# Graph attention layers, multi-head self-attention and mixture-of-experts feed-forward on 1250 nodes

A Trainium2 kernel in raw Bass, and a series of changes to it. Each change is traced through the code, then its result is given.

The kernel gives each engine its own stream and orders the streams with counted semaphores and with `leave`/`enter` phase boundaries. It first turns the edge list into a count matrix: the vector engine fills four rotating one-hot slots in `ohd` and `ohs`, and the tensor engine multiplies them into PSUM, block by block, paced by `oh_ready` and `oh_free`. Beside that, the scalar engine computes the first layer norm's statistics, and weights are loaded through two staging slots and split into a high and a low part by the scalar and pool engines (`w_in0`, `w_in1`, `w_hi`, `w_lo`). Two graph-attention layers, a multi-head attention layer and eight experts follow. Many buffers share SBUF bytes, and the phase boundaries and counted semaphores keep their uses apart.

## The inputs

The reference program's inputs, by name, type and shape:

~~~text
x: float32 [1250, 768]
src: int32 [41250]
dst: int32 [41250]
L0_gnn_W1: float32 [768, 768]
L0_gnn_att_src1: float32 [768]
L0_gnn_att_dst1: float32 [768]
L0_gnn_b1: float32 [768]
L0_gnn_W2: float32 [768, 768]
L0_gnn_att_src2: float32 [768]
L0_gnn_att_dst2: float32 [768]
L0_gnn_b2: float32 [768]
L0_ffn_Wqkv: float32 [768, 2304]
L0_ffn_Wproj: float32 [768, 768]
L0_ffn_Wrouter: float32 [768, 8]
L0_ffn_W1: float32 [8, 768, 384]
L0_ffn_W2: float32 [8, 384, 768]
L0_ffn_ln1_g: float32 [768]
L0_ffn_ln1_b: float32 [768]
L0_ffn_ln2_g: float32 [768]
L0_ffn_ln2_b: float32 [768]
~~~

## The kernel

This version passes the check below. Parts that the changes do not touch are left out, as marked.

~~~python
import numpy as np
import concourse.bass as bass
from concourse import mybir
from contextlib import ExitStack
N = 1250
P = 125
T = N // P
D = 768
KD = D // 128
HALF = D // 2
EDGES = 41250
H = 12
HD = D // H
NE = 8
FF = 384
KF = FF // 128
EPS = 1e-5
SLOPE = 0.2
FAR = 1e30
CHUNKS = [(0, 418), (418, 416), (834, 416)]
GQ = 250
NG = N // GQ
UNITS = NG * T // 2
RING = 5
LAG = 3
BANK = 512
EROWS = -(-EDGES // 128)
LEAD = 3
ECOLS = LEAD + 3 * 128
ALL_STEPS = 1 + LEAD + EROWS + (-(1 + LEAD + EROWS)) % 8
STRIDE = 32
NEAR_STEPS = 40
WINDOW = NEAR_STEPS - 1
class Order:
    def __init__(self, eng, sem):
        self.eng, self.sem, self.base, self.turn, self.n = eng, sem, 0, 0, 0
    def did(self, ins):
        ins.then_inc(self.sem, 1)
        self.n += 1
    def wait(self):
        self.eng.wait_ge(self.sem, self.turn + (self.base + self.n))
    def loop(self, i, per):
        self.base, self.n, self.turn, self.per = self.base + self.n, 0, i * per, per
    def end(self, turns):
        assert self.n == self.per, (self.n, self.per)
        self.base, self.n, self.turn = self.base + turns * self.per, 0, 0
def build(nc, x, src, dst, gw1, gas1, gad1, gb1, gw2, gas2, gad2, gb2,
          wqkv, wproj, wrouter, w1, w2, ln1g, ln1b, ln2g, ln2b, out):
    f32, f32r, bf16, f16 = mybir.dt.float32, mybir.dt.float32r, mybir.dt.bfloat16, mybir.dt.float16
    i32, u32, u16 = mybir.dt.int32, mybir.dt.uint32, mybir.dt.uint16
    ALU, ACT, AX = mybir.AluOpType, mybir.ActivationFunctionType, mybir.AxisListType
    size = {f32: 4, f32r: 4, bf16: 2, f16: 2, i32: 4, u32: 4, u16: 2}
    ds = bass.ds
    hid_d = nc.dram_tensor("hid_d", (N, D), f32).ap()
    x1_d = nc.dram_tensor("x1_d", (N, D), f32).ap()
    xa_d = nc.dram_tensor("xa_d", (N, D), f32).ap()
    xn_d = nc.dram_tensor("xn_d", (N, D), f32).ap()
    base = (nc.sbuf_base + 63) // 64 * 64
    top = [0]
    def put(name, shape, dt, at=None):
        n = int(np.prod(shape[1:])) * size[dt]
        n = (n + 31) // 32 * 32
        if at is None:
            at = top[0]
            top[0] += n
        put.end = at + n
        assert base + put.end <= nc.sbuf_usable_end, (name, put.end)
        return nc.alloc_sbuf_tensor_at(name, shape, dt, offset=base + at)
# ... lines 69 to 81 left out
    FREE = top[0]
    att = put("att", [P, 2, D], f32)
    brow = put("brow", [P, D], f32)
    WAT = top[0]
# ... lines 86 to 88 left out
    HLO = top[0]
# ... lines 90 to 94 left out
    LAT = top[0]
    lg2 = put("lg2", [P, 2, N], f32)
    cand = put("cand", [P, N], bf16)
    tin = put("tin", [P, 2, D], f32)
    wst = put("wst", [128, 2, D], f32)
    PTAT = top[0]
    pthi = put("pthi", [P, 2, N], f32r)
    ptlo = put("ptlo", [P, 2, N], f32r)
    txhi = put("txhi", [128, 2, D - 18], f32r, at=PTAT)
    txlo = put("txlo", [128, 2, D - 18], f32r, at=put.end)
    xres = put("xres", [P, 2, D], f32, at=WAT)
    xab = put("xab", [P, 2, D], f32, at=put.end)
    xnb = put("xnb", [P, 2, D], f32, at=put.end)
    lnrow = put("lnrow", [P, 2, D], f32, at=put.end)
    ohs = put("ohs", [128, 4, N], f16, at=LAT)
    ohd = put("ohd", [128, 4, P], f16, at=PTAT)
    iota = put("iota", [128, N], f16, at=put.end)
    edge = put("edge", [128, 2, ECOLS], f32, at=put.end)
    selfc = put("selfc", [128, T], f32, at=put.end)
    eraw = put("eraw", [128, 2, 3, 128], i32, at=put.end)
    efl = put("efl", [128, 2, 3, 128], f32, at=put.end)
    lohi = put("lohi", [128, 2, ECOLS], f32, at=put.end)
    viol = put("viol", [128, 4], f32, at=put.end)
    GRAPH_TOP = top[0]
    XT = FREE
    xthi = put("xthi", [128, KD, N], f32r, at=XT)
    xtlo = put("xtlo", [128, KD, N], f32r, at=put.end)
    VAT = put.end
    val = put("val", [P, H // 2, T, 128], f32, at=VAT)
    HEADS = put.end
    outt = put("outt", [128, H // 2, T * 128], f32, at=VAT)
# ... lines 126 to 182 left out
    with ctx:
        ps = ctx.enter_context(nc.psum_tensor("ps", [128, 8 * BANK], f32))
        sems = {}
        def sem(name):
            if name not in sems:
                sems[name] = ctx.enter_context(nc.semaphore(name))
            return sems[name]
        def bank(b, rows=128, cols=BANK):
            return ps[0:rows, b * BANK:b * BANK + cols]
        def two(b, rows, cols):
            return ps[0:rows, b * BANK:(b + 2) * BANK].rearrange("p (a c) -> p a c", a=2)[:, :, 0:cols]
        def halves(ap):
            return ap.rearrange("p (a c) -> p a c", a=2)
        ENGINES = ("tensor", "vector", "scalar", "gpsimd", "sync")
        def alone(eng):
            eng.sem_inc(sem("passed"), 1)
        def leave(eng, name):
            eng.drain().then_inc(sem(f"left_{name}"), 1)
        def enter(eng, name, phase, others=ENGINES):
            for o in others:
                if o != name:
                    eng.wait_ge(sem(f"left_{o}"), phase)
        def three(pe, o, lhi, llo, rhi, rlo, start, stop):
            pe.matmul(o, lhi, rhi, start=start, stop=False)
            pe.matmul(o, llo, rhi, start=False, stop=False)
            return pe.matmul(o, lhi, rlo, start=False, stop=stop)
        def load_split_sp(sp, n, dram, stage):
            for k in range(KD):
                if k >= 2:
                    sp.wait_ge(sem("w_lo"), KD * n + k - 1)
                sp.dma_start(stage[:, k % 2, :], dram[k * 128:(k + 1) * 128, :]).then_inc(sem(f"w_in{k % 2}"), 16)
        def split_act(act, n, stage, hi, chunks=range(KD)):
            for k in chunks:
                act.wait_ge(sem(f"w_in{k % 2}"), 16 * (KD // 2 * n + k // 2 + 1))
                act.activation(hi[:, k, :], stage[:, k % 2, :], ACT.Copy).then_inc(sem("w_hi"), 1)
        def split_pool(pool, n, stage, hi, lo, chunks=range(KD)):
            for k in chunks:
                pool.wait_ge(sem("w_hi"), KD * n + k + 1)
                pool.tensor_tensor(lo[:, k, :], stage[:, k % 2, :], hi[:, k, :].bitcast(f32), ALU.subtract)\
                    .then_inc(sem("w_lo"), 1)
# ... lines 223 to 251 left out
        def gemm_hi(act, n, hi, t, u):
            act.wait_ge(sem("tile_raw"), t + (T * n + 3))
            act.wait_ge(sem("tile_y"), t + (T * n + 1))
            act.activation(halves(hi[:, u, :]), two(2 * u, 128, 3 * P), ACT.Copy).then_inc(sem("tile_hi"), 1)
        def gemm_lo(dve, n, hi, lo, t, u):
            dve.wait_ge(sem("tile_hi"), t + (T * n + 1))
            dve.tensor_tensor(halves(lo[:, u, :]), two(2 * u, 128, 3 * P), halves(hi[:, u, :]).bitcast(f32),
                              ALU.subtract).then_inc(sem("tile_lo"), 1)
# ... lines 260 to 277 left out
        def scores_act(act, n, i, u):
            t = 2 * i + u
            act.wait_ge(sem("tile_y"), t + (T * n + 3))
            act.activation(halves(hhi[:, ds(t, 1), :].rearrange("p o d -> p (o d)")), two(4 + 2 * u, P, HALF), ACT.Copy)\
                .then_inc(sem("tile_yhi"), 1)
        def h_phase_dve(dve, n):
# ... lines 284 to 291 left out
            scores_dve(dve, n, T // 2 - 1, 1)
        def h_phase_act(act, n, row=None):
            row = row or (lambda t, u: None)
            row(0, 0)
# ... lines 296 to 314 left out
        def agg_pe(pe, n):
# ... lines 316 to 343 left out
            sums(T - 1, 1)
        def agg_pool(pool, n, extra=None):
            pool.wait_ge(sem("agg_esb"), 2 * n + 2)
            def candidates(t):
                pool.wait_ge(sem("agg_maxed"), t + (T * n + 1))
                alone(pool)
                pool.tensor_tensor(cand[:, :], esb[:, :], far[:, ds(t, 1), :].rearrange("p o n -> p (o n)"),
                                   ALU.subtract).then_inc(sem("agg_cand"), 1)
# ... lines 352 to 357 left out
            if extra:
                with pool.Fori(0, (T - 4) // 2) as i:
                    for v in range(2):
                        extra(2 * i + (4 + v), v)
        def agg_steps(eng, step, order=None, per=0):
            for k in range(3):
                step(k, k)
# ... lines 365 to 371 left out
            for k in range(T - 3, T + 3):
                step(k, k)
        def agg_act(act, n, extra=None):
            act.wait_ge(sem("agg_esb_raw"), n + 1)
            act.activation(halves(esb[:, 0:1000]), two(0, P, 500), ACT.Copy).then_inc(sem("agg_esb"), 1)
            act.activation(esb[:, 1000:N], bank(2, P, 250), ACT.Copy).then_inc(sem("agg_esb"), 1)
            act.wait_ge(sem("agg_esb"), 2 * n + 2)
            def sloped(t, u):
                act.wait_ge(sem("agg_raw"), t + (T * n + 1))
                act.activation(lg2[:, u, :], esb[:, :], ACT.Identity, scale=SLOPE, bias=ed02[:, ds(t, 1)])\
                    .then_inc(sem("agg_sl"), 1)
            def exponential(t, u):
                act.wait_ge(sem("agg_l"), t + (T * n + 1))
                act.activation(lg2[:, u, :], lg2[:, u, :], ACT.Exp, bias=zsum[:, u, 0:1]).then_inc(sem("agg_e"), 1)
            def higher(t, u):
                act.wait_ge(sem("agg_raw"), t + (T * n + 3))
                act.wait_ge(sem("agg_sum"), t + (T * n + 1))
                act.activation(halves(pthi[:, u, 0:1000]), two(0, P, 500), ACT.Copy).then_inc(sem("agg_hi"), 1)
                act.activation(pthi[:, u, 1000:N], bank(2, P, 250), ACT.Copy).then_inc(sem("agg_hi"), 1)
            def step(s, k):
                u = k % 2
# ... lines 393 to 414 left out
            def leaky(t, u):
                dve.wait_ge(sem("agg_sl"), t + (T * n + 1))
                dve.wait_ge(sem("agg_m"), t + (T * n + 1))
                dve.scalar_tensor_tensor(lg2[:, u, :], esb[:, :], ed[:, ds(t, 1)], lg2[:, u, :], ALU.add, ALU.max)\
                    .then_inc(sem("agg_l"), 1)
            def weigh(t, u):
                dve.wait_ge(sem("agg_e"), t + (T * n + 1))
                dve.scalar_tensor_tensor(lg2[:, u, :], lg2[:, u, :], 1.0,
                                         cnt[:, ds(t, 1), :].rearrange("p o n -> p (o n)"), ALU.mult, ALU.mult,
                                         accum_out=wsum[:, ds(t, 1)]).then_inc(sem("agg_w"), 1)
            def lower(t, u):
                dve.wait_ge(sem("agg_hi"), 2 * t + (2 * T * n + 2))
                dve.tensor_tensor(halves(ptlo[:, u, 0:1000]), two(0, P, 500), halves(pthi[:, u, 0:1000]).bitcast(f32), ALU.subtract)
                dve.tensor_tensor(ptlo[:, u, 1000:N], bank(2, P, 250), pthi[:, u, 1000:N].bitcast(f32), ALU.subtract)\
                    .then_inc(sem("agg_lo"), 1)
            def ending(t, u):
                order.did(dve.reciprocal(zsum[:, u, 5:6], wsum[:, ds(t, 1)]))
                dve.wait_ge(sem("agg_sum"), t + (T * n + 3))
                order.wait()
                finish(t, u)
# ... lines 435 to 458 left out
        PAIR = 2 * UNITS
        ROUGH_AT = (6, 8, 10, 12, 13, 15, 17, 18, 20, 21)
        MAXIMA_AT, SET_M_AT, SPLIT_AT, SET_K_AT, SET_Q_AT, SPLIT_QK_AT = 22, 23, 2, 3, 7, 9
        def place(e, j):
            n = UNITS * e + j
            return n % 3, 2 if n < 2 else 3
        def by_pool(j):
            return j % 5 in (0, 4)
        def wait_lo(eng, p, e, j):
            n = UNITS * e + j
            pool = by_pool(j)
            each = sum(by_pool(k) == pool for k in range(PAIR))
            count = sum(by_pool(k) == pool for k in range(n + 1)) - sum(by_pool(k) == pool for k in range(n + 1, 0))
            eng.wait_ge(sem("pr_lo_pool" if pool else "pr_lo"), each * p + (count + 3))
        def attention_pe(pe):
            pe.sem_inc(sem("pv"), PV0)
            def project(p, between=None, ahead=None):
                pe.wait_ge(sem("wq_lo"), p + 2)
                if not isinstance(p, int):
# ... lines 478 to 521 left out
            def weighted(p, e, j):
# ... lines 523 to 536 left out
                last.then_inc(sem("pv"), 1)
            def start(p, e, between=lambda j: None):
                pe.wait_ge(sem("m_set"), 4 * p + (2 * e + 2))
                pe.wait_ge(sem("qk_split"), 2 * p + (e + 1))
# ... lines 541 to 552 left out
            def tail(p, e):
                for j in range(UNITS - LAG, UNITS):
                    weighted(p, e, j)
# ... lines 556 to 574 left out
        def attention_act(act):
            def split_qk(p):
                act.wait_ge(sem("wq_in"), 32 * p + 32)
                if not isinstance(p, int):
                    act.wait_ge(sem("qk_raw"), 6 * p)
                act.activation(wqhi[:, :, :, :].rearrange("p m k c -> p (m k c)"),
                               wqst[:, :, :, :].rearrange("p m k c -> p (m k c)"), ACT.Copy).then_inc(sem("wq_hi"), 1)
            def set_raw(p, chunks=range(6)):
                if not isinstance(p, int) and chunks[0] == 0:
                    act.wait_ge(sem("qk_split"), 2 * p)
                for j in chunks:
                    m, c = j // 3, j % 3
                    at, n = CHUNKS[c]
                    act.wait_ge(sem("qk_raw"), 6 * p + (j + 1))
                    act.activation(raw[:, m, at:at + n], bank(c, 128, n), ACT.Copy).then_inc(sem("raw_set"), 1)
            def set_k(p, e):
                r = 64 * e
                act.wait_ge(sem("raw_set"), 6 * p + 6)
                act.wait_ge(sem("q_hi"), 2 * p + e + 1)
                act.activation(kst[64 - r:128 - r, e, :], raw[r:r + 64, 1, :], ACT.Copy).then_inc(sem("kst_set"), 1)
            def set_q(p, e):
                r = 64 * e
                act.activation(q2[r:r + 64, e, :], qst[r:r + 64, e, :].bitcast(f32), ACT.Copy).then_inc(sem("q2_set"), 1)
            def set_m(p, e):
                r = 64 * (1 - e)
                act.wait_ge(sem("m_raw"), 2 * p + e + 1)
                act.activation(halves(q2[r:r + 1, e, 0:1000]), two(0, 1, 500), ACT.Copy).then_inc(sem("m_set"), 1)
                act.activation(q2[r:r + 1, e, 1000:N], bank(2, 1, 250), ACT.Copy).then_inc(sem("m_set"), 1)
            def exps(p, e, between):
                for j in range(UNITS):
# ... lines 605 to 643 left out
        def attention_dve(dve, order):
# ... lines 645 to 664 left out
            def maximum(p, e, t):
                dve.wait_ge(sem("rough"), 20 * p + (10 * e + t + 1))
                dve.tensor_reduce(mcol[:, e, t:t + 1], ps[0:P, 0:N], AX.X, ALU.max, negate=True).then_inc(sem("max"), 1)
            def outputs(p, e, g):
# ... lines 669 to 675 left out
                dve.tensor_tensor(outt[64 * e:64 * e + HD, ds(p, 1), g * GQ:(g + 1) * GQ].rearrange("c o q -> c (o q)"),
                                  ps[0:HD, b:b + GQ], rz[:, slot, :], ALU.mult).then_inc(sem("o_row"), 1)
            def head(p, e, other):
                for j in range(UNITS):
# ... lines 680 to 691 left out
            def pair(p, last):
                head(p, 0, (p, 1))
                head(p, 1, None if last else (p + 1, 0))
# ... lines 695 to 703 left out
        def experts_pe(pe):
            def expert(e):
                pe.wait_ge(sem("w1_lo"), e + 2)
                for c, (at, n) in enumerate(CHUNKS):
                    for f in range(KF):
                        j = KF * c + f
                        pe.wait_ge(sem("gelu"), 9 * e + (j + 1))
                        for k in range(KD):
                            last = three(pe, bank(j % 3, 128, n), w1hi[:, k, f * 128:(f + 1) * 128],
                                         w1lo[:, k, f * 128:(f + 1) * 128], yhi[:, k, at:at + n],
                                         ylo[:, k, at:at + n], k == 0, k == KD - 1)
                        last.then_inc(sem("hid"), 1)
                pe.wait_ge(sem("w2_lo"), e + 2)
                for t in range(T):
                    u = t % 2
                    c = next(c for c, (at, n) in enumerate(CHUNKS) if (t + 1) * P <= at + n)
                    pe.wait_ge(sem("ht"), 9 * e + KF * (c + 1))
                    pe.wait_ge(sem("added"), T * e + (t + 1))
                    for h in range(2):
                        for f in range(KF):
                            last = three(pe, bank(3 + 2 * u + h, P, HALF), hthi[:, f, t * P:(t + 1) * P],
                                         htlo[:, f, t * P:(t + 1) * P], w2hi[:, f, h * HALF:(h + 1) * HALF],
                                         w2lo[:, f, h * HALF:(h + 1) * HALF], f == 0, f == KF - 1)
                    last.then_inc(sem("ey"), 1)
            with pe.Fori(0, NE) as e:
                expert(e)
        block = ctx.enter_context(nc.Block())
        x_t = x.rearrange("(t p) d -> p t d", p=P)
        bcast = lambda v: v.rearrange("(o d) -> o d", o=1).broadcast_to([P, D])
        PH_EDGES, PH_H1, PH_G1, PH_H2, PH_G2, PH_V, PH_ATT, PH_O, PH_T, PH_R = range(1, 11)
        @block.sync
        def _(sp):
            sp.wait_ge(sem("eraw_clear"), 1)
            for a, e in ((0, src), (1, dst)):
                sp.dma_start(eraw[:, a, 0:2, :], e[0:256 * 128].rearrange("(c p k) -> p c k", c=2, p=128)).then_inc(sem("edges_in"), 16)
                full = EDGES // 128 - 256
                sp.dma_start(eraw[0:full, a, 2, :], e[256 * 128:(256 + full) * 128].rearrange("(p k) -> p k", p=full)).then_inc(sem("edges_in"), 16)
                sp.dma_start(eraw[full:full + 1, a, 2, 0:EDGES % 128],
                             e[(256 + full) * 128:EDGES].rearrange("(p k) -> p k", p=1)).then_inc(sem("edges_in"), 16)
            load_split_sp(sp, 0, gw1, wst)
            for g in range(2):
                sp.dma_start(xall[:, 5 * g:5 * g + 5, :], x_t[:, 5 * g:5 * g + 5, :]).then_inc(sem(f"x_in{g}"), 16)
            sp.dma_start(att[:, 0, :], bcast(gas1)).then_inc(sem("att_in"), 16)
            sp.dma_start(att[:, 1, :], bcast(gad1)).then_inc(sem("att_in"), 16)
            sp.dma_start(brow[:, :], bcast(gb1)).then_inc(sem("brow_in"), 16)
            leave(sp, "sync")
            leave(sp, "sync")
            enter(sp, "sync", PH_H1, ("tensor", "vector", "scalar"))
            sp.dma_start(att[:, 0, :], bcast(gas2)).then_inc(sem("att_in"), 16)
            sp.dma_start(att[:, 1, :], bcast(gad2)).then_inc(sem("att_in"), 16)
            sp.sem_inc(sem("g1_out0"), 16)
            sp.sem_inc(sem("g1_out1"), 16)
            with sp.Fori(0, T // 2) as i:
                for u in range(2):
                    sp.wait_ge(sem("g1_row"), 2 * i + u + 1)
                    sp.dma_start(hid_d.rearrange("(t p) d -> p t d", p=P)[:, ds(2 * i + u, 1), :], tin[:, u, :])\
                        .then_inc(sem(f"g1_out{u}"), 16)
            load_split_sp(sp, 1, gw2, wst)
            for u in range(2):
                sp.wait_ge(sem(f"g1_out{u}"), 16 * (T // 2 + 1))
# ... lines 764 to 796 left out
            def load_qk(p):
                sp.wait_ge(sem("wq_lo"), p + 1)
                for m in range(2):
                    sp.dma_start(wqst[:, m, :, :], wqkv.rearrange("(k r) c -> r k c", r=128)[:, :, ds(m * D + p * 128, 128)])\
                        .then_inc(sem("wq_in"), 16)
# ... lines 802 to 819 left out
            def load_w1(e):
                sp.wait_ge(sem("w1_lo"), e + 1)
                sp.dma_start(w1st[:, :, :], w1.rearrange("e (k r) f -> e r k f", r=128)[ds(e, 1), :, :, :]
                             .rearrange("o r k f -> (o r) k f")).then_inc(sem("w1_in"), 16)
            def load_w2(e):
                sp.wait_ge(sem("w2_lo"), e + 1)
                sp.dma_start(w2st[:, :, :], w2.rearrange("e (k r) f -> e r k f", r=128)[ds(e, 1), :, :, :]
                             .rearrange("o r k f -> (o r) k f")).then_inc(sem("w2_in"), 16)
# ... lines 828 to 841 left out
        def _(pool):
# ... lines 843 to 846 left out
            order.did(pool.memset(edge[:, :, :], -1.0))
            order.did(pool.iota(iota[:, :], [[1, N]], base=0, channel_multiplier=0, allow_small_or_imprecise_dtypes=True))
            order.did(pool.iota(selfc[:, :], [[P, T]], base=0, channel_multiplier=1, allow_small_or_imprecise_dtypes=True))
            for j in range(T):
                start = 0 if j == 0 else STRIDE * (j - 1) + WINDOW
                end = STRIDE * j + WINDOW if j < T - 1 else ECOLS
                if start < end:
                    order.did(pool.memset(lohi[:, 0, start:end], float(P * j)))
                start, end = STRIDE * j, (STRIDE * (j + 1) if j < T - 1 else ECOLS)
                order.did(pool.memset(lohi[:, 1, start:end], float(P * (j + 1))))
            order.wait()
            order.did(pool.affine_select(out=ident[:, :], in_=ident[:, :], compare_op=ALU.not_equal, fill=1.0,
                                         base=0, pattern=[[-1, 128]], channel_multiplier=1))
            order.wait()
            pool.sem_inc(sem("consts"), 1)
            split_pool(pool, 0, wst, whi, wlo)
            leave(pool, "gpsimd")
            leave(pool, "gpsimd")
            enter(pool, "gpsimd", PH_H1, ("tensor", "vector", "scalar"))
            agg_pool(pool, 0, None)
            split_pool(pool, 1, wst, whi, wlo)
            leave(pool, "gpsimd")
            leave(pool, "gpsimd")
            enter(pool, "gpsimd", PH_H2)
            def affine(t, u):
                pool.wait_ge(sem("xn_normed"), t + 1)
                pool.tensor_tensor(xnb[:, u, :], xnb[:, u, :], lnrow[:, 0, :], ALU.mult).then_inc(sem("xn_scaled"), 1)
                pool.wait_ge(sem("xn_scaled"), t + 1)
                pool.tensor_tensor(xnb[:, u, :], xnb[:, u, :], lnrow[:, 1, :], ALU.add).then_inc(sem("xn_row"), 1)
            pool.wait_ge(sem("lnrow_in"), 32)
            agg_pool(pool, 1, affine)
# ... lines 878 to 904 left out
            def split_qk(p):
                pool.wait_ge(sem("wq_hi"), p + 1)
                pool.tensor_tensor(wqlo[:, :, :, :], wqst[:, :, :, :], wqhi[:, :, :, :].bitcast(f32), ALU.subtract)\
                    .then_inc(sem("wq_lo"), 1)
            def set_v(p, e, part):
# ... lines 910 to 914 left out
                else:
                    pool.wait_ge(sem("v_hi"), 2 * p + (e + 1))
                    alone(pool)
                    pool.tensor_tensor(vlo[:, e, :, :], values, vhi[:, e, :, 0:HD].bitcast(f32), ALU.subtract)\
                        .then_inc(sem("v_set"), 1)
            def head(p, e, steps):
                for j in range(UNITS):
                    if by_pool(j):
# ... lines 923 to 941 left out
            def second(t, u, i):
# ... lines 943 to 945 left out
                alone(pool)
                pool.tensor_tensor(xt_, xt_, row2[:, 0, :], ALU.mult).then_inc(sem("n2_scaled"), 1)
                pool.wait_ge(sem(f"x1r_in{u}"), 16 * i + 16)
                alone(pool)
                pool.tensor_tensor(at_, at_, x1in[:, u, :], ALU.add).then_inc(sem("x1r_free"), 1)
                pool.wait_ge(sem("n2_scaled"), t + 1)
                alone(pool)
                pool.tensor_tensor(xt_, xt_, row2[:, 1, :], ALU.add).then_inc(sem("n2_row"), 1)
            with pool.Fori(0, T // 2) as i:
                second(2 * i, 0, i)
# ... lines 956 to 960 left out
            def split_w(n, e, st, hi, lo):
                pool.wait_ge(sem(f"{n}_hi"), e + 1)
                pool.tensor_tensor(lo[:, :, :], st[:, :, :], hi[:, :, :].bitcast(f32), ALU.subtract)\
                    .then_inc(sem(f"{n}_lo"), 1)
            split_w("w1", 0, w1st, w1hi, w1lo)
            leave(pool, "gpsimd")
            enter(pool, "gpsimd", PH_T, ("tensor", "vector", "scalar"))
            pool.iota(iota8[:, :], [[1, NE]], base=0, channel_multiplier=0, allow_small_or_imprecise_dtypes=True)\
                .then_inc(sem("iota8"), 1)
            leave(pool, "gpsimd")
            with pool.Fori(0, NE - 1) as e:
                split_w("w2", e, w2st, w2hi, w2lo)
                split_w("w1", e + 1, w1st, w1hi, w1lo)
            split_w("w2", NE - 1, w2st, w2hi, w2lo)
        @block.tensor
        def _(pe):
            pe.wait_ge(sem("consts"), 1)
            pe.wait_ge(sem("edges_f"), 1)
            for a in range(2):
                for c in range(3):
                    last = pe.transpose(ps[:, a * BANK + c * 128:a * BANK + (c + 1) * 128], efl[:, a, c, :], ident[:, :])
            last.then_inc(sem("edges_t"), 1)
            pe.wait_ge(sem("viol"), 1)
            pe.matmul(ps[0:1, 2 * BANK:2 * BANK + 1], viol[:, 0:1], viol[:, 1:2], start=True, stop=True).then_inc(sem("viol_sum"), 1)
            pe.wait_ge(sem("flag"), 1)
            spread = pe.value_load(flag[0:1, 0:1], min_val=0, max_val=1)
            pe.sem_inc(sem("oh_free"), 8)
            pe.sem_inc(sem("block_read"), 2)
            pe.sem_inc(sem("tile_raw"), 2)
            pe.sem_inc(sem("tile_y"), 2)
            pe.sem_inc(sem("agg_raw"), 2)
            pe.sem_inc(sem("agg_sum"), 2)
            def count_edges(steps):
                turns = steps // 8
                with pe.Fori(0, T // 2) as jj:
                    for v in range(2):
                        pe.wait_ge(sem("block_read"), 2 * jj + v + 1)
                        def turn(r, first, last):
                            for u in range(8):
                                pe.wait_ge(sem("oh_ready"), (2 * jj + v) * steps + r * 8 + (u + 1))
                                for c, (a, b) in enumerate(((0, 512), (512, 1024), (1024, N))):
                                    mm = pe.matmul(ps[0:P, (3 * v + c) * BANK:(3 * v + c) * BANK + b - a],
                                                   ohd[:, u % 4, :], ohs[:, u % 4, a:b],
                                                   start=first and u == 0, stop=last and u == 7)
                                mm.then_inc(sem("oh_free"), 1)
                        turn(0, True, False)
                        with pe.Fori(1, turns - 1) as r:
                            turn(r, False, False)
                        turn(turns - 1, False, True)
                        pe.wait_ge(sem("oh_free"), (2 * jj + v + 1) * steps + 8)
                        pe.sem_inc(sem("block_done"), 1)
            with pe.If(spread == 0):
                count_edges(NEAR_STEPS)
            with pe.Else():
                count_edges(ALL_STEPS)
            leave(pe, "tensor")
            enter(pe, "tensor", PH_EDGES)
            def ready_x(t, u):
                pe.wait_ge(sem("h1_row"), t + 1)
            pe.wait_ge(sem("w_lo"), KD * 1)
            gemm_pe(pe, 0, lambda t, u: tin[:, u, :], ready_x, txhi, txlo, whi, wlo)
            leave(pe, "tensor")
            enter(pe, "tensor", PH_H1, ("vector", "scalar"))
            agg_pe(pe, 0)
            leave(pe, "tensor")
            enter(pe, "tensor", PH_G1)
            pe.wait_ge(sem("w_lo"), KD * 2)
            def slot_ready(m):
                def ready(t, u):
                    pe.wait_ge(sem(f"tile_in{u}"), 8 * t + (8 * T * m + 16 - 8 * u))
                return ready
# ... lines 1032 to 1057 left out
            pe.wait_ge(sem("wr_split"), 1)
            for c, (at, n) in enumerate(CHUNKS):
                for k in range(KD):
                    last = three(pe, bank(c, NE, n), wrhi[:, k, :], wrlo[:, k, :], yhi[:, k, at:at + n],
                                 ylo[:, k, at:at + n], k == 0, k == KD - 1)
                last.then_inc(sem("logt_raw"), 1)
            pe.wait_ge(sem("logt"), 3)
            for t in range(T):
                last = pe.transpose(ps[0:P, 3 * BANK + t * NE:3 * BANK + (t + 1) * NE], logt[:, t * P:(t + 1) * P], ident[0:NE, 0:NE])
            last.then_inc(sem("logit_raw"), 1)
            leave(pe, "tensor")
            enter(pe, "tensor", PH_R, ("vector", "scalar"))
            experts_pe(pe)
        @block.scalar
        def _(act):
            split_act(act, 0, wst, whi)
            for t in range(T):
                act.wait_ge(sem(f"x_in{t // 5}"), 16)
                if t:
                    act.wait_ge(sem("ln_sum"), t)
                act.activation(esb[:, 0:D], xall[:, t, :], ACT.Copy, accum_out=lnc[:, t, 0:1]).then_inc(sem("ln_sum"), 1)
            act.wait_ge(sem("ln_sum"), T)
            act.activation(lnc[:, :, 1:2], lnc[:, :, 0:1], ACT.Copy, scale=-1.0 / D).then_inc(sem("ln_mean"), 1)
            act.wait_ge(sem("ln_mean"), 1)
            for t in range(T):
                act.activation(xall[:, t, :], xall[:, t, :], ACT.Identity, bias=lnc[:, t, 1:2]).then_inc(sem("ln_cen"), 1)
            act.wait_ge(sem("ln_cen"), T)
            for t in range(T):
                if t:
                    act.wait_ge(sem("ln_sq"), t)
                act.activation(esb[:, 0:D], xall[:, t, :], ACT.Square, accum_out=lnc[:, t, 2:3]).then_inc(sem("ln_sq"), 1)
            act.wait_ge(sem("ln_sq"), T)
            act.wait_ge(sem("eps"), 1)
            act.activation(lnc[:, :, 4:5], lnc[:, :, 2:3], ACT.Sqrt, scale=1.0 / D, bias=viol[0:P, 3:4])\
                .then_inc(sem("ln_sqrt"), 1)
            with act.Fori(0, T // 2) as jj:
                for v in range(2):
                    act.wait_ge(sem("block_done"), 2 * jj + v + 1)
                    got = ps[0:P, 3 * v * BANK:3 * v * BANK + N]
                    act.activation(cnt[:, ds(2 * jj + v, 1), :].rearrange("p o n -> p (o n)"), got, ACT.Copy)
                    act.activation(far[:, ds(2 * jj + v, 1), :].rearrange("p o n -> p (o n)"), got, ACT.Relu,
                                   scale=-FAR, bias=viol[0:P, 2:3]).then_inc(sem("block_read"), 1)
            act.wait_ge(sem("ln_rstd"), 1)
            leave(act, "scalar")
            enter(act, "scalar", PH_EDGES, ("vector",))
            def normed(t, u):
                act.wait_ge(sem("tile_raw"), t + 1)
                act.activation(tin[:, u, :], xall[:, ds(t, 1), :].rearrange("p o d -> p (o d)"), ACT.Copy,
                               scale=lnc[:, ds(t, 1), 5:6].rearrange("p o c -> p (o c)")).then_inc(sem("h1_row"), 1)
            h_phase_act(act, 0, normed)
            leave(act, "scalar")
            enter(act, "scalar", PH_H1, ("tensor", "vector"))
            agg_act(act, 0, None)
            split_act(act, 1, wst, whi)
            leave(act, "scalar")
# ... lines 1113 to 1116 left out
            def norms(s, k):
                a, b = 0 <= k - 2 < T, 0 <= k - 3 < T
                u, v = k % 2, (k - 3) % 2
                if a:
                    act.wait_ge(sem("var_a"), s - 1)
                    act.activation(stat[:, u, 1:2], stat[:, u, 1:2], ACT.Sqrt).then_inc(sem("root_a"), 1)
                if b:
                    act.wait_ge(sem("var_b"), s - 2)
                    act.activation(stat[:, v, 5:6], stat[:, v, 5:6], ACT.Sqrt).then_inc(sem("root_b"), 1)
                if a:
                    act.wait_ge(sem("rstd_a"), s - 1)
# ... lines 1128 to 1139 left out
            def v_hi(t, u):
                act.wait_ge(sem("v_copied"), t + 1)
                gemm_hi(act, 2, vxhi, t, u)
            def v_out(t, u):
                act.wait_ge(sem("tile_y"), t + (2 * T + 3))
                act.activation(val[:, :, ds(t, 1), :].rearrange("p (a r) o c -> p a r (o c)", a=2),
                               two(4 + 2 * u, P, HALF).rearrange("p a (r c) -> p a r c", c=128), ACT.Copy)\
                    .then_inc(sem("tile_yfree"), 1)
# ... lines 1148 to 1161 left out
            def norm2(t, u):
                act.wait_ge(sem("var_c"), t + 1)
                act.activation(stat[:, u, 1:2], stat[:, u, 1:2], ACT.Sqrt).then_inc(sem("root_c"), 1)
                act.wait_ge(sem("rstd_c"), t + 1)
                act.activation(xn2[:, ds(t, 1), :].rearrange("p o d -> p (o d)"),
                               acc[:, ds(t, 1), :].rearrange("p o d -> p (o d)"), ACT.Identity,
                               scale=stat[:, u, 2:3], bias=stat[:, u, 3:4]).then_inc(sem("n2_normed"), 1)
            def o_hi(t, u):
                act.wait_ge(sem("tile_y"), t + (3 * T + 1))
                act.activation(oxhi[:, u, :].rearrange("p (k c) -> p k c", k=KD), outt[:, :, ds(t * P, P)], ACT.Copy)\
                    .then_inc(sem("tile_hi"), 1)
# ... lines 1173 to 1190 left out
            def split_w(n, e, st, hi):
                act.wait_ge(sem(f"{n}_in"), 16 * e + 16)
                act.activation(hi[:, :, :].rearrange("p k c -> p (k c)"), st[:, :, :].rearrange("p k c -> p (k c)"), ACT.Copy)\
                    .then_inc(sem(f"{n}_hi"), 1)
# ... lines 1195 to 1197 left out
            act.wait_ge(sem("wr_in"), 16)
            act.activation(wrhi[:, :, :], wrst[:, :, :], ACT.Copy).then_inc(sem("wr_hi"), 1)
            for c, (at, n) in enumerate(CHUNKS):
                act.wait_ge(sem("logt_raw"), c + 1)
                act.activation(logt[:, at:at + n], bank(c, NE, n), ACT.Copy).then_inc(sem("logt"), 1)
            act.wait_ge(sem("gap"), 1)
            act.activation(gcol[:, :, 1:2], gcol[:, :, 0:1], ACT.Exp).then_inc(sem("gap_exp"), 1)
# ... lines 1205 to 1219 left out
                expert(e, True)
            expert(NE - 1, False)
        @block.vector
        def _(dve):
            order = Order(dve, sem("dve_order"))
            dve.sem_inc(sem("tile_lo"), 2)
            dve.sem_inc(sem("tile_yfree"), 2)
            dve.sem_inc(sem("agg_lo"), 1)
            dve.sem_inc(sem("agg_read"), 2)
            dve.sem_inc(sem("agg_maxed"), 1)
            dve.wait_ge(sem("consts"), 1)
            dve.wait_ge(sem("edges_in"), 96)
            dve.tensor_copy(efl[:, :, :, :], eraw[:, :, :, :]).then_inc(sem("edges_f"), 1)
            order.did(dve.memset(viol[:, 1:2], 1.0))
            order.did(dve.memset(viol[:, 2:3], FAR))
            dve.memset(viol[:, 3:4], EPS).then_inc(sem("eps"), 1)
            dve.wait_ge(sem("edges_t"), 1)
            order.did(dve.tensor_copy(edge[:, :, LEAD:ECOLS], two(0, 128, 384)))
            order.wait()
            d_ = edge[:, 1, :]
            order.did(dve.tensor_tensor(lohi[:, 0, :], d_, lohi[:, 0, :], ALU.is_lt))
            order.did(dve.tensor_tensor(lohi[:, 1, :], d_, lohi[:, 1, :], ALU.is_ge))
            order.wait()
            order.did(dve.tensor_tensor(lohi[:, 0, :], lohi[:, 0, :], lohi[:, 1, :], ALU.add))
            order.wait()
            dve.scalar_tensor_tensor(lohi[:, 1, :], d_, 0.0, lohi[:, 0, :], ALU.is_ge, ALU.mult, accum_out=viol[:, 0:1])\
                .then_inc(sem("viol"), 1)
            dve.wait_ge(sem("viol_sum"), 1)
            dve.tensor_scalar(flag[0:1, 0:1], ps[0:1, 2 * BANK:2 * BANK + 1], 0.0, None, ALU.is_gt).then_inc(sem("flag"), 1)
            dve.wait_ge(sem("flag"), 1)
            spread = dve.value_load(flag[0:1, 0:1], min_val=0, max_val=1)
            def one_hots(steps, stride):
                turns = steps // 8
                with dve.Fori(0, T) as j:
                    def turn(r, first):
                        for u in range(8):
                            dve.wait_ge(sem("oh_free"), j * steps + r * 8 + (u + 5))
                            if first and u == 0:
                                s_col = d_col = selfc[:, ds(j, 1)]
                            else:
                                q = j * stride + r * 8 + (u - 1)
                                s_col, d_col = edge[:, 0, ds(q, 1)], edge[:, 1, ds(q, 1)]
                            dve.tensor_scalar(ohd[:, u % 4, :], iota[:, ds(j * P, P)], d_col, None, ALU.is_equal)
                            dve.tensor_scalar(ohs[:, u % 4, :], iota[:, :], s_col, None, ALU.is_equal)\
                                .then_inc(sem("oh_ready"), 1)
                    turn(0, True)
                    with dve.Fori(1, turns) as r:
                        turn(r, False)
            with dve.If(spread == 0):
                one_hots(NEAR_STEPS, STRIDE)
            with dve.Else():
                one_hots(ALL_STEPS, 0)
            dve.wait_ge(sem("ln_sqrt"), 1)
            dve.reciprocal(lnc[:, :, 5:6], lnc[:, :, 4:5]).then_inc(sem("ln_rstd"), 1)
            leave(dve, "vector")
            dve.wait_ge(sem("att_in"), 32)
            h_phase_dve(dve, 0)
            diag_dve(dve, 0)
            leave(dve, "vector")
# ... lines 1279 to 1281 left out
            def finish1(t, u):
# ... lines 1283 to 1286 left out
                dve.sem_inc(sem("agg_read"), 1)
                dve.tensor_scalar(tin[:, u, :], tin[:, u, :], 0.0, None, ALU.max).then_inc(sem("g1_row"), 1)
            nothing = lambda s, k: None
            agg_dve(dve, order, 0, 4, nothing, finish1, nothing)
# ... lines 1291 to 1299 left out
            def moments(row, u, c, v):
# ... lines 1301 to 1305 left out
                order.wait()
                dve.tensor_scalar(stat[:, u, c + 1:c + 2], stat[:, u, c + 1:c + 2], EPS, None, ALU.add).then_inc(sem(f"var_{v}"), 1)
            def inverse(t, u, c, v):
                dve.wait_ge(sem(f"root_{v}"), t + 1)
                order.did(dve.reciprocal(stat[:, u, c + 2:c + 3], stat[:, u, c + 1:c + 2]))
                order.wait()
                dve.scalar_tensor_tensor(stat[:, u, c + 3:c + 4], stat[:, u, c:c + 1], -1.0, stat[:, u, c + 2:c + 3],
                                         ALU.mult, ALU.mult).then_inc(sem(f"rstd_{v}"), 1)
            def finish2(t, u):
                dve.wait_ge(sem(f"x1_out{u}"), 8 * t + (16 - 8 * u))
# ... lines 1316 to 1325 left out
            def before2(s, k):
                if 0 <= k - 3 < T:
                    dve.wait_ge(sem("xa_row"), s - 3 + 1)
                    moments(xab[:, (k - 3) % 2, :], (k - 3) % 2, 4, "b")
            def after2(s, k):
                if 0 <= k - 2 < T:
                    inverse(s - 2, k % 2, 0, "a")
                if 0 <= k - 3 < T:
                    inverse(s - 3, (k - 3) % 2, 4, "b")
# ... lines 1335 to 1421 left out
            def expert(e, last):
# ... lines 1423 to 1432 left out
                for t in range(T):
                    dve.wait_ge(sem("ey"), T * e + (t + 1))
                    dve.scalar_tensor_tensor(halves(acc[:, t, :]), two(3 + 2 * (t % 2), P, HALF), gate[:, t, ds(e, 1)],
                                             halves(acc[:, t, :]), ALU.mult, ALU.add).then_inc(sem("added"), 1)
                    if last:
                        dve.wait_ge(sem("added"), T * e + (t + 3))
# ... lines 1439 to 1442 left out
_INS = ['x', 'src', 'dst', 'L0_gnn_W1', 'L0_gnn_att_src1', 'L0_gnn_att_dst1', 'L0_gnn_b1', 'L0_gnn_W2',
        'L0_gnn_att_src2', 'L0_gnn_att_dst2', 'L0_gnn_b2', 'L0_ffn_Wqkv', 'L0_ffn_Wproj', 'L0_ffn_Wrouter',
        'L0_ffn_W1', 'L0_ffn_W2', 'L0_ffn_ln1_g', 'L0_ffn_ln1_b', 'L0_ffn_ln2_g', 'L0_ffn_ln2_b']
def kernel(**inputs):
# ... lines 1447 to 1450 left out
    for name in _INS:
        a = np.ascontiguousarray(inputs[name])
        arrays[f"in_{name}_dram"] = a
        args.append(nc.dram_tensor(f"in_{name}_dram", a.shape, mybir.dt.from_np(a.dtype), kind="ExternalInput").ap())
    o = nc.dram_tensor("out_0_dram", (N, D), mybir.dt.float32, kind="ExternalOutput").ap()
# ... lines 1456 to 1459 left out
~~~

## The check

Each version is built for the chip and then run in the instruction-level simulator with its race detector on. The run must end, and the outputs must be finite and agree with the reference within bounds. A version can fail by a data race (a PSUM bank conflict among them), a semaphore race, a deadlock, NaN or inf, wrong values, a read of memory that it has not written, or a refusal by the build. The simulator fills memory that was never written with NaN and refuses most reads of bytes that still belong to an earlier tile.

## Change 1, to the kernel above

~~~diff
--- before.py
+++ after.py
@@ -991,17 +991,17 @@
             pe.sem_inc(sem("agg_raw"), 2)
             pe.sem_inc(sem("agg_sum"), 2)
             def count_edges(steps):
-                turns = steps // 8
+                turns = steps // 4
                 with pe.Fori(0, T // 2) as jj:
                     for v in range(2):
                         pe.wait_ge(sem("block_read"), 2 * jj + v + 1)
                         def turn(r, first, last):
-                            for u in range(8):
-                                pe.wait_ge(sem("oh_ready"), (2 * jj + v) * steps + r * 8 + (u + 1))
+                            for u in range(4):
+                                pe.wait_ge(sem("oh_ready"), (2 * jj + v) * steps + r * 4 + (u + 1))
                                 for c, (a, b) in enumerate(((0, 512), (512, 1024), (1024, N))):
                                     mm = pe.matmul(ps[0:P, (3 * v + c) * BANK:(3 * v + c) * BANK + b - a],
-                                                   ohd[:, u % 4, :], ohs[:, u % 4, a:b],
-                                                   start=first and u == 0, stop=last and u == 7)
+                                                   ohd[:, u, :], ohs[:, u, a:b],
+                                                   start=first and u == 0, stop=last and u == 3)
                                 mm.then_inc(sem("oh_free"), 1)
                         turn(0, True, False)
                         with pe.Fori(1, turns - 1) as r:
~~~

`count_edges` on the tensor engine now runs turns of four steps, indexing `ohd` and `ohs` by `u`, while `one_hots` keeps its turns of eight. Two things are to be checked: whether each `oh_ready` wait covers the step whose one-hots the matmuls read from slot `u`, and whether `start` and `stop` are set only on the first and last steps of each block.

`one_hots` writes step `r * 8 + u` of a block into slot `u % 4` and then raises `oh_ready` by one. A block has 40 or 328 steps, both multiples of 4, so step s always lies in slot s % 4. In the new turn, step `r * 4 + u` reads slot `u`, the same remainder, and waits for `(2 * jj + v) * steps + r * 4 + (u + 1)`, the count which that very step brings. At global step G the vector engine waits for `oh_free` at G + 5; the counter began at 8, so steps up to G - 4, the slot's last reader, are finished. Each slot is full when read and kept until read.

With 40 steps `turns` is 10: turn 0, the loop over 1 to 8, then turn 9; with 328 it is 82. `start` holds only at step 0, and `stop` only at `u == 3` of the last turn, step 39 or 327. The three matmuls of a step use separate banks `3 * v + c`. By the Trainium skill's page "PSUM — Partial Sum Buffer", the first clears the bank's written bits and later ones add, so every step is summed once.

Verdict: it passes the check.

Result: the version passed the check.

## Change 2, on top of change 1

~~~diff
--- before.py
+++ after.py
@@ -27,7 +27,7 @@
 EROWS = -(-EDGES // 128)
 LEAD = 3
 ECOLS = LEAD + 3 * 128
-ALL_STEPS = 1 + LEAD + EROWS + (-(1 + LEAD + EROWS)) % 8
+ALL_STEPS = 1 + LEAD + EROWS + (-(1 + LEAD + EROWS)) % 4
 STRIDE = 32
 NEAR_STEPS = 40
 WINDOW = NEAR_STEPS - 1
@@ -740,9 +740,9 @@
                 sp.dma_start(eraw[0:full, a, 2, :], e[256 * 128:(256 + full) * 128].rearrange("(p k) -> p k", p=full)).then_inc(sem("edges_in"), 16)
                 sp.dma_start(eraw[full:full + 1, a, 2, 0:EDGES % 128],
                              e[(256 + full) * 128:EDGES].rearrange("(p k) -> p k", p=1)).then_inc(sem("edges_in"), 16)
-            load_split_sp(sp, 0, gw1, wst)
             for g in range(2):
                 sp.dma_start(xall[:, 5 * g:5 * g + 5, :], x_t[:, 5 * g:5 * g + 5, :]).then_inc(sem(f"x_in{g}"), 16)
+            load_split_sp(sp, 0, gw1, wst)
             sp.dma_start(att[:, 0, :], bcast(gas1)).then_inc(sem("att_in"), 16)
             sp.dma_start(att[:, 1, :], bcast(gad1)).then_inc(sem("att_in"), 16)
             sp.dma_start(brow[:, :], bcast(gb1)).then_inc(sem("brow_in"), 16)
@@ -859,6 +859,11 @@
                                          base=0, pattern=[[-1, 128]], channel_multiplier=1))
             order.wait()
             pool.sem_inc(sem("consts"), 1)
+            for t in range(T):
+                pool.wait_ge(sem("ln_sum"), t + 1)
+                pool.tensor_scalar(lnc[:, t, 1:2], lnc[:, t, 0:1], -1.0 / D, None, ALU.mult).then_inc(sem("ln_mean"), 1)
+            pool.wait_ge(sem("ln_sq"), T)
+            pool.tensor_scalar(lnc[:, :, 3:4], lnc[:, :, 2:3], 1.0 / D, EPS, ALU.mult, ALU.add).then_inc(sem("ln_var"), 1)
             split_pool(pool, 0, wst, whi, wlo)
             leave(pool, "gpsimd")
             leave(pool, "gpsimd")
@@ -984,8 +989,7 @@
             pe.matmul(ps[0:1, 2 * BANK:2 * BANK + 1], viol[:, 0:1], viol[:, 1:2], start=True, stop=True).then_inc(sem("viol_sum"), 1)
             pe.wait_ge(sem("flag"), 1)
             spread = pe.value_load(flag[0:1, 0:1], min_val=0, max_val=1)
-            pe.sem_inc(sem("oh_free"), 8)
-            pe.sem_inc(sem("block_read"), 2)
+            pe.sem_inc(sem("oh_free"), 4)
             pe.sem_inc(sem("tile_raw"), 2)
             pe.sem_inc(sem("tile_y"), 2)
             pe.sem_inc(sem("agg_raw"), 2)
@@ -1007,7 +1011,7 @@
                         with pe.Fori(1, turns - 1) as r:
                             turn(r, False, False)
                         turn(turns - 1, False, True)
-                        pe.wait_ge(sem("oh_free"), (2 * jj + v + 1) * steps + 8)
+                        pe.wait_ge(sem("oh_free"), (2 * jj + v + 1) * steps + 4)
                         pe.sem_inc(sem("block_done"), 1)
             with pe.If(spread == 0):
                 count_edges(NEAR_STEPS)
@@ -1070,26 +1074,23 @@
             experts_pe(pe)
         @block.scalar
         def _(act):
-            split_act(act, 0, wst, whi)
             for t in range(T):
                 act.wait_ge(sem(f"x_in{t // 5}"), 16)
                 if t:
                     act.wait_ge(sem("ln_sum"), t)
                 act.activation(esb[:, 0:D], xall[:, t, :], ACT.Copy, accum_out=lnc[:, t, 0:1]).then_inc(sem("ln_sum"), 1)
-            act.wait_ge(sem("ln_sum"), T)
-            act.activation(lnc[:, :, 1:2], lnc[:, :, 0:1], ACT.Copy, scale=-1.0 / D).then_inc(sem("ln_mean"), 1)
-            act.wait_ge(sem("ln_mean"), 1)
             for t in range(T):
+                act.wait_ge(sem("ln_mean"), t + 1)
                 act.activation(xall[:, t, :], xall[:, t, :], ACT.Identity, bias=lnc[:, t, 1:2]).then_inc(sem("ln_cen"), 1)
             act.wait_ge(sem("ln_cen"), T)
             for t in range(T):
                 if t:
                     act.wait_ge(sem("ln_sq"), t)
                 act.activation(esb[:, 0:D], xall[:, t, :], ACT.Square, accum_out=lnc[:, t, 2:3]).then_inc(sem("ln_sq"), 1)
-            act.wait_ge(sem("ln_sq"), T)
-            act.wait_ge(sem("eps"), 1)
-            act.activation(lnc[:, :, 4:5], lnc[:, :, 2:3], ACT.Sqrt, scale=1.0 / D, bias=viol[0:P, 3:4])\
-                .then_inc(sem("ln_sqrt"), 1)
+            split_act(act, 0, wst, whi)
+            act.wait_ge(sem("ln_var"), 1)
+            act.activation(lnc[:, :, 4:5], lnc[:, :, 3:4], ACT.Sqrt).then_inc(sem("ln_sqrt"), 1)
+            act.sem_inc(sem("block_read"), 2)
             with act.Fori(0, T // 2) as jj:
                 for v in range(2):
                     act.wait_ge(sem("block_done"), 2 * jj + v + 1)
@@ -1249,18 +1250,18 @@
             dve.wait_ge(sem("flag"), 1)
             spread = dve.value_load(flag[0:1, 0:1], min_val=0, max_val=1)
             def one_hots(steps, stride):
-                turns = steps // 8
+                turns = steps // 4
                 with dve.Fori(0, T) as j:
                     def turn(r, first):
-                        for u in range(8):
-                            dve.wait_ge(sem("oh_free"), j * steps + r * 8 + (u + 5))
+                        for u in range(4):
+                            dve.wait_ge(sem("oh_free"), j * steps + r * 4 + (u + 1))
                             if first and u == 0:
                                 s_col = d_col = selfc[:, ds(j, 1)]
                             else:
-                                q = j * stride + r * 8 + (u - 1)
+                                q = (j * stride + r * 4 + (u - 1)) if stride else (r * 4 + (u - 1))
                                 s_col, d_col = edge[:, 0, ds(q, 1)], edge[:, 1, ds(q, 1)]
-                            dve.tensor_scalar(ohd[:, u % 4, :], iota[:, ds(j * P, P)], d_col, None, ALU.is_equal)
-                            dve.tensor_scalar(ohs[:, u % 4, :], iota[:, :], s_col, None, ALU.is_equal)\
+                            dve.tensor_scalar(ohd[:, u, :], iota[:, ds(j * P, P)], d_col, None, ALU.is_equal)
+                            dve.tensor_scalar(ohs[:, u, :], iota[:, :], s_col, None, ALU.is_equal)\
                                 .then_inc(sem("oh_ready"), 1)
                     turn(0, True)
                     with dve.Fori(1, turns) as r:
~~~

`one_hots` moves to four-step turns too, and the first layer norm's mean and variance go to the pool engine, with the weight load after the `xall` loads and the split after the statistics. Two things are to be checked: whether the waits on `ln_sum`, `ln_mean`, `w_hi` and `w_lo` leave every engine able to proceed, and whether `oh_free`, starting at 4, lets `one_hots` rewrite a slot only after its matmuls.

The sync queue issues both `xall` loads before `load_split_sp`, so `x_in0` and `x_in1` reach 16 without any weight. The scalar engine brings `ln_sum` to 10, the pool engine answers each tile with `ln_mean`, and the centring and `Square` loops bring `ln_sq` to 10. `split_act` follows the `Square` loop in the scalar stream, and `split_pool` follows the wait for `ln_sq` at 10. Chunks 0 and 1 load with no wait; chunk 0 raises `w_hi` and then `w_lo` to 1, which the load of chunk 2 asks for, and so on to chunk 5. `ln_var` precedes `split_pool`, so `Sqrt` and the `block_read` increment follow. No wait depends on a later one.

At global step G `one_hots` waits for `oh_free` at G + 1. The counter is 4 plus the finished steps, so step G - 4, the last reader of slot G % 4, is done. The increment sits on the step's third matmul, and the Trainium skill's page "TensorE: Matmul & The Clock Gate" states that matmuls complete in program order. `ALL_STEPS` is 328 still, and the highest `edge` column is 326 of 387 for either stride.

Verdict: it passes the check.

Result: the version passed the check.

## Change 3, on top of change 2

~~~diff
--- before.py
+++ after.py
@@ -1233,7 +1233,6 @@
             dve.tensor_copy(efl[:, :, :, :], eraw[:, :, :, :]).then_inc(sem("edges_f"), 1)
             order.did(dve.memset(viol[:, 1:2], 1.0))
             order.did(dve.memset(viol[:, 2:3], FAR))
-            dve.memset(viol[:, 3:4], EPS).then_inc(sem("eps"), 1)
             dve.wait_ge(sem("edges_t"), 1)
             order.did(dve.tensor_copy(edge[:, :, LEAD:ECOLS], two(0, 128, 384)))
             order.wait()
~~~

The vector engine no longer writes `EPS` into `viol[:, 3:4]` and no longer increments `eps`. Two things are to be checked: whether no remaining instruction reads `viol[:, 3:4]` or waits on `eps`, and whether the write of `FAR` to `viol[:, 2:3]` is still ordered before the scalar engine's `Relu` reads it as bias.

In the version it starts from, the pool engine forms `lnc[:, :, 3:4]` as `lnc[:, :, 2:3]` times `1.0 / D` plus `EPS`, and the scalar engine takes `act.activation(lnc[:, :, 4:5], lnc[:, :, 3:4], ACT.Sqrt)` after `ln_var`. `EPS` is an immediate there, as it is in `moments`. The tensor engine reads columns 0 and 1 of `viol`, and the `Relu` reads column 2. Column 3 and `eps` therefore carry nothing that the computation uses.

The memsets of `viol[:, 1:2]` and `viol[:, 2:3]` each go through `order.did`; the removed one raised `eps` instead, so it was never in that count. The copy into `edge` is the third counted instruction, and the next `order.wait()` asks `dve_order` for 3, which needs the write of `FAR` to have finished. Only behind that wait come the `lohi` compares, `viol`, `viol_sum`, `flag`, the one-hots with `oh_ready`, the matmuls and `block_done`, for which the scalar engine waits before its `Relu`. The bias is written before it is read.

Verdict: it passes the check.

Result: the version passed the check.

## Change 4, on top of change 2

~~~diff
--- before.py
+++ after.py
@@ -740,9 +740,9 @@
                 sp.dma_start(eraw[0:full, a, 2, :], e[256 * 128:(256 + full) * 128].rearrange("(p k) -> p k", p=full)).then_inc(sem("edges_in"), 16)
                 sp.dma_start(eraw[full:full + 1, a, 2, 0:EDGES % 128],
                              e[(256 + full) * 128:EDGES].rearrange("(p k) -> p k", p=1)).then_inc(sem("edges_in"), 16)
+            load_split_sp(sp, 0, gw1, wst)
             for g in range(2):
                 sp.dma_start(xall[:, 5 * g:5 * g + 5, :], x_t[:, 5 * g:5 * g + 5, :]).then_inc(sem(f"x_in{g}"), 16)
-            load_split_sp(sp, 0, gw1, wst)
             sp.dma_start(att[:, 0, :], bcast(gas1)).then_inc(sem("att_in"), 16)
             sp.dma_start(att[:, 1, :], bcast(gad1)).then_inc(sem("att_in"), 16)
             sp.dma_start(brow[:, :], bcast(gb1)).then_inc(sem("brow_in"), 16)
@@ -1233,7 +1233,6 @@
             dve.tensor_copy(efl[:, :, :, :], eraw[:, :, :, :]).then_inc(sem("edges_f"), 1)
             order.did(dve.memset(viol[:, 1:2], 1.0))
             order.did(dve.memset(viol[:, 2:3], FAR))
-            dve.memset(viol[:, 3:4], EPS).then_inc(sem("eps"), 1)
             dve.wait_ge(sem("edges_t"), 1)
             order.did(dve.tensor_copy(edge[:, :, LEAD:ECOLS], two(0, 128, 384)))
             order.wait()
~~~

The `gw1` load goes back ahead of the two `xall` loads on the sync queue, and the `EPS` memset with its `eps` increment is removed. Two things are to be checked: whether no remaining instruction needs `viol[:, 3:4]` or `eps`, and whether the `w_lo` waits in `load_split_sp` can be met before the `xall` loads are issued.

`EPS` reaches the first layer norm through the pool engine's `tensor_scalar` into `lnc[:, :, 3:4]`, and the `Sqrt` reads that column after `ln_var`. The `Relu` takes its bias from `viol[:, 2:3]`, whose memset is still counted by `order.did`. Removing the memset of column 3 and its increment harms nothing.

`load_split_sp` issues chunks 0 and 1 of `gw1` freely, then at `k` = 2 waits for `w_lo` at 1. That increment comes from chunk 0 of `split_pool`. In the pool stream `split_pool` stands behind ten waits on `ln_sum` and the wait for `ln_sq` at 10, so the pool engine stops at the first of them, `ln_sum` at 1.

`ln_sum` is raised by the scalar engine's first loop, whose first act is to wait for `x_in0` at 16. The load that raises `x_in0` now stands after `load_split_sp` on the sync queue and is never issued. Sync waits for pool, pool for scalar and scalar for sync, with `w_lo`, `ln_sum` and `x_in0` all at 0: the run cannot end.

Verdict: it deadlocks.

Result: the version deadlocked.

~~~text
DeadlockException: Deadlock detected!
simulate(): machine quiescent with 19 timeline(s) still parked — deadlock:
  core 0 I-162: parked on SemWait { wait: SyncWait { sync_type: semaphore, id: 104, ant_name: Some("w_lo"), wait_mode: sem_ge_imm, wait_value: Some(1), wait_reg: None }, receive_overhead_ns: 0 }
  core 0 I-539: parked on SemWait { wait: SyncWait { sync_type: semaphore, id: 152, ant_name: Some("ln_sum"), wait_mode: sem_ge_imm, wait_value: Some(1), wait_reg: None }, receive_overhead_ns: 35 }
  core 0 I-541: parked on DeviceAcquire { device: Engine { engine: Pool, component: WAIT_STAGE }, role: OTHER, parts: DeviceParts { mask: 65535, mode: 0 } }
  core 0 I-543: parked on DeviceAcquire { device: Engine { engine: Pool, component: WAIT_STAGE }, role: OTHER, parts: DeviceParts { mask: 65535, mode: 0 } }
[cut]
~~~

## Change 5, on top of change 2

~~~diff
--- before.py
+++ after.py
@@ -1074,6 +1074,7 @@
             experts_pe(pe)
         @block.scalar
         def _(act):
+            split_act(act, 0, wst, whi)
             for t in range(T):
                 act.wait_ge(sem(f"x_in{t // 5}"), 16)
                 if t:
@@ -1233,7 +1234,6 @@
             dve.tensor_copy(efl[:, :, :, :], eraw[:, :, :, :]).then_inc(sem("edges_f"), 1)
             order.did(dve.memset(viol[:, 1:2], 1.0))
             order.did(dve.memset(viol[:, 2:3], FAR))
-            dve.memset(viol[:, 3:4], EPS).then_inc(sem("eps"), 1)
             dve.wait_ge(sem("edges_t"), 1)
             order.did(dve.tensor_copy(edge[:, :, LEAD:ECOLS], two(0, 128, 384)))
             order.wait()
~~~

A `split_act(act, 0, wst, whi)` call is added at the head of the scalar stream, the later call stays, and the `EPS` memset with its `eps` increment is removed. Two things are to be checked: whether the added call's `w_in0` and `w_in1` waits can be met before `ln_sum` advances, and whether `w_hi` counts still match the chunks that `split_pool` awaits.

The sync queue issues both `xall` loads, then chunks 0 and 1 of `gw1`, and at `k` = 2 waits for `w_lo` at 1. The added `split_act` now opens the scalar stream: chunk 0 meets `w_in0` at 16, chunk 1 meets `w_in1` at 16, and chunk 2 needs `w_in0` at 32, that is, the load sync is holding back. `w_lo` comes from `split_pool`, which in the pool stream stands behind the waits on `ln_sum`, the first for 1. `ln_sum` is raised by the scalar loop that follows the added call. Scalar waits for sync, sync for pool and pool for scalar; although `x_in0` arrives, the scalar engine never reaches its wait on it.

Each `split_act` call raises `w_hi` by 6, so two calls would give 12, while `split_pool(pool, 1, wst, whi, wlo)` waits for 7 to 12 and would pass before the second weight is split. That is a second fault. It is not reached, because the first call halts with `w_hi` at 2 and the circle is already closed. The dropped `EPS` memset plays no part, since `Sqrt` reads `lnc[:, :, 3:4]`.

Verdict: it deadlocks.

Result: the version deadlocked.

~~~text
DeadlockException: Deadlock detected!
simulate(): machine quiescent with 23 timeline(s) still parked — deadlock:
  core 0 I-164: parked on SemWait { wait: SyncWait { sync_type: semaphore, id: 106, ant_name: Some("w_lo"), wait_mode: sem_ge_imm, wait_value: Some(1), wait_reg: None }, receive_overhead_ns: 0 }
  core 0 I-539: parked on SemWait { wait: SyncWait { sync_type: semaphore, id: 152, ant_name: Some("ln_sum"), wait_mode: sem_ge_imm, wait_value: Some(1), wait_reg: None }, receive_overhead_ns: 35 }
  core 0 I-541: parked on DeviceAcquire { device: Engine { engine: Pool, component: WAIT_STAGE }, role: OTHER, parts: DeviceParts { mask: 65535, mode: 0 } }
  core 0 I-543: parked on DeviceAcquire { device: Engine { engine: Pool, component: WAIT_STAGE }, role: OTHER, parts: DeviceParts { mask: 65535, mode: 0 } }
[cut]
~~~

## Change 6, to the kernel above

~~~diff
--- before.py
+++ after.py
@@ -107,7 +107,7 @@
     xnb = put("xnb", [P, 2, D], f32, at=put.end)
     lnrow = put("lnrow", [P, 2, D], f32, at=put.end)
     ohs = put("ohs", [128, 4, N], f16, at=LAT)
-    ohd = put("ohd", [128, 4, P], f16, at=PTAT)
+    ohd = put("ohd", [128, 8, P], f16, at=PTAT)
     iota = put("iota", [128, N], f16, at=put.end)
     edge = put("edge", [128, 2, ECOLS], f32, at=put.end)
     selfc = put("selfc", [128, T], f32, at=put.end)
~~~

The buffer `ohd` is declared with eight slots instead of four, which moves `iota` through `viol`, placed after it by `put.end`, to higher addresses. Two things are to be checked: whether the moved buffers overlap only memory whose other uses are ordered apart from theirs, and whether `one_hots` and `count_edges` still address the same `ohd` slot for each step.

`ohd` starts at `PTAT`. Four slots of 125 fp16 values take 1000 bytes, padded to 1024; eight take 2000, padded to 2016, so `iota` through `viol` rise by 992 bytes. Those seven take 14976 bytes, and the chain now ends at `PTAT` + 16992. `pthi` and `ptlo` hold 10016 bytes each from `PTAT`, up to 20032, so the chain stays inside them; `xthi` restarts placement at `XT`. `h_phase_act`, which uses the `txhi` bytes, stands behind ten `block_done` waits and `enter(act, "scalar", PH_EDGES, ("vector",))`, and `agg_act` behind `PH_H1`. `leave` is a drain, which the Trainium skill's page "PSUM — Partial Sum Buffer" says waits for the engine to go idle. The edge buffers are finished before their bytes are reused.

Both `one_hots` and `count_edges` run `u` over 0 to 7 and index `ohd[:, u % 4, :]`, so writer and reader of step `r * 8 + u` name the same slot among 0 to 3, and slots 4 to 7 stay idle. `oh_free` still frees a slot four steps later, which matches that reuse.

Verdict: it passes the check.

Result: the version passed the check.
